# A change to a kernel

A Trainium2 kernel in raw Bass for eight cores. Each change is traced through the code before it is run; then its result is given, and at the end why.

## The kernel

This version passes the check below. Lines that stand in the diff are not repeated here, as marked.

~~~python
from contextlib import ExitStack
import concourse.bass as bass
from concourse import mybir
ALU = mybir.AluOpType
ACT = mybir.ActivationFunctionType
AX = mybir.AxisListType
F32 = mybir.dt.float32
P = 128
LAYERS = 2
RANK = 2
CORES = 8
TB = 128
SB = 2
MATS = TB
BATCHES = TB // MATS
PIECES = 1
SIDE = 128
PAIRS = SIDE // SB
GROUP = 8
# ... lines 20 to 27 stand in the diff
PARTS = 2
PHASES = (("k", 0), ("q", 0), ("q", 1), ("k", 1))
def build(nc, x, base, q_factors, k_factors, out):
    STRIPS, HALVES = x.shape[:2]
    M = base.shape[2]
# ... lines 33 to 161 stand in the diff
            second = factor[:, :, FIRSTS:].rearrange("p r (f n) -> p r f n", f=RANK)
            eng.wait_ge(factors_loaded[b][i % DEPTH], (i // DEPTH + 1) * 16)
            if i:
                eng.wait_ge(built[b], i)
            eng.tensor_tensor(diag, same_m[:, :].rearrange("p (o n) -> p o n", o=1).broadcast_to([P, count, M]),
                              of_diag, ALU.mult).then_inc(multiplied_out[b], 1)
            eng.tensor_tensor(second, second, first, ALU.mult).then_inc(multiplied_out[b], 1)
            if kind == "q":
                eng.wait_ge(base_ready, 1)
                eng.wait_ge(multiplied_out[b], i * 2 + 1)
# ... lines 172 to 185 stand in the diff
            if kind == "k":
                return buf[:, b * GROUP_PAIRS:(b + 1) * GROUP_PAIRS, :, :]
            return buf[:, :, b * GROUP:(b + 1) * GROUP, :]
        def products(p, b):
            v = prod[:, b % SLOTS, :, :]
            if PHASES[p][0] == "k":
                return v.rearrange("p (a w) t -> p a t w", w=SB)
# ... lines 193 to 258 stand in the diff
        def _(pool):
            pool.memset(ident[:, :], 0.0).then_inc(ident_zero, 1)
            pool.wait_ge(ident_zero, 1)
# ... lines 262 to 363 stand in the diff
    from concourse.bass_utils import run_bass_kernel_spmd
    _, M, T, S = inputs["x"].shape
    E = P // M
    HALVES = T // E // TB
    STRIPS = S // CORES // SB
    arrays = [{} for _ in range(CORES)]
    nc = bacc.Bacc("TRN2", target_bir_lowering=False, num_devices=1)
    def dram(name, every):
        for core, a in enumerate(every):
            arrays[core][name] = a
        return nc.dram_tensor(name, every[0].shape, F32, kind="ExternalInput").ap()
    def layers(part):
        return np.stack([np.asarray(inputs[f"L{l}_conv_{part}"]) for l in range(LAYERS)]).squeeze()
    def own(a):
        return [np.ascontiguousarray(c) for c in a]
    xs = np.asarray(inputs["x"]).reshape(M, E, HALVES, BATCHES, MATS, CORES, STRIPS, SB)
    x = dram("x_tiles", own(xs.transpose(5, 6, 2, 3, 0, 1, 4, 7).reshape(CORES, STRIPS, HALVES, BATCHES, P, MATS, SB)))
    base = dram("base", [np.repeat(layers("w"), E, axis=1)] * CORES)
    def factors(kind):
        first = np.concatenate([layers(kind + "w1"), layers(kind + "dd")[:, :, None]], axis=2)
        second = layers(kind + "w2")
        first = first.transpose(3, 0, 1, 2)
        second = np.broadcast_to(second.reshape(1, *second.shape[:2], RANK * M), (*first.shape[:3], RANK * M))
        return np.concatenate([first, second], axis=3)
    q = factors("q").reshape(M, LAYERS, E, HALVES, PIECES, -1).transpose(1, 3, 4, 0, 2, 5)
    q_factors = dram("q_factors", [np.ascontiguousarray(q).reshape(LAYERS, HALVES, PIECES, P, -1)] * CORES)
    k = factors("k").reshape(M, LAYERS, CORES, STRIPS, PIECES, -1).transpose(2, 1, 3, 4, 0, 5)
    k_factors = dram("k_factors", own(np.repeat(k, E, axis=4)))
    out = nc.dram_tensor("out_tiles", x.shape, F32, kind="ExternalOutput").ap()
    build(nc, x, base, q_factors, k_factors, out)
    r = run_bass_kernel_spmd(nc, arrays, core_ids=list(range(CORES)))
    ys = np.stack([r.results[c]["out_tiles"] for c in range(CORES)])
    ys = ys.reshape(CORES, STRIPS, HALVES, BATCHES, M, E, MATS, SB).transpose(4, 5, 2, 3, 6, 0, 1, 7)
    return np.ascontiguousarray(ys).reshape(1, M, T, S)
~~~

## The check

Each version is built for the chip and then run in the instruction-level simulator with its race detector on. The run must end, and the outputs must be finite and agree with the reference within bounds. A version can fail by a data race, a semaphore race, a deadlock, NaN or inf, wrong values, a read of memory that it has not written, or a refusal by the build. The simulator fills memory that was never written with NaN and refuses most reads of bytes that still belong to an earlier tile. The race detector takes semaphore waits and drains, with what follows from them, as order. Queue order serves between TensorE's matmuls and transposes, except in the row-tile case below; on another engine it does not order a compute instruction's write after an earlier compute instruction's read, whatever the distance. It also counts as data races, when nothing orders them, two engines on one PSUM bank and 32-partition quadrant, reads included; two matmuls from different row tiles of one tiling mode into one bank and quadrant; and two Pool instructions in which different Q7 cores both read or both write the same 16 partitions, the cores being counted from each operand's start partition. A wait on an engine's compute instruction covers its earlier compute instructions. Most reads of SBUF or PSUM bytes last written under another tensor's name are refused, padding included.

## Change 1, to the kernel above

~~~diff
--- before.py
+++ after.py
@@ -20,8 +20,11 @@
 GROUPS = SIDE // GROUP
 GROUP_PAIRS = GROUP // SB
 SLOTS = 4
-ROUNDS = GROUPS // SLOTS
-PIECE = 2 * GROUP
+ROUND = GROUP * SLOTS
+ROUNDS = SIDE // ROUND
+RINGS = 2
+STAGES = 8
+AHEAD = STAGES - RINGS
 FIRSTS = RANK + 1
 DEPTH = 3
 WARMUPS = 9
@@ -33,129 +36,82 @@
     FACTORS = FIRSTS + RANK * M
     E = P // M
     BLOCKS = STRIPS // PAIRS
-    CL = BLOCKS * SIDE
     TILES = [(h, bl) for h in range(HALVES) for bl in range(BLOCKS)]
+    STEPS = [(tile, p, r) for tile in range(len(TILES)) for p in range(len(PHASES)) for r in range(ROUNDS)]
     assert x.shape[2] == 1 and TB == SIDE
-    def pieces(kind, layer, which):
-        return [(kind, layer, which, range(n, n + PIECE)) for n in range(0, SIDE, PIECE)]
-    k00, k01, k10, k11 = (pieces("k", l, bl) for l in range(LAYERS) for bl in range(BLOCKS))
-    q00, q10 = pieces("q", 0, 0), pieces("q", 1, 0)
-    k00[:1] = [("k", 0, 0, range(GROUP)), ("k", 0, 0, range(GROUP, PIECE))]
-    dve_builds = {"start": k00[:1]}
-    pool_builds = {"start": k00[1:2]}
-    def at(builds, tile, phase, *by_round):
-        for r, some in enumerate(by_round):
-            builds[tile, phase, r] = list(some)
-    at(dve_builds, 0, 0, [k00[2], k00[3], k00[4], k00[5], k00[6]], [], [q00[1], q00[2], k00[7], k00[8]], [q00[3], q00[4]])
-    at(pool_builds, 0, 0, [], [q00[0]], [], [])
-    at(dve_builds, 0, 1, [q00[5]], [q00[7]], [q10[0], k10[0]], [k10[1]])
-    at(pool_builds, 0, 1, [q00[6]], [], [q10[1], q10[2], q10[3]], [k10[2]])
-    at(dve_builds, 0, 2, [q10[4]], [q10[6], k10[3], k10[4]], [q10[7], k10[6], k10[7]], [k01[0], k01[1]])
-    at(pool_builds, 0, 2, [q10[5]], [k10[5]], [], [])
-    at(dve_builds, 0, 3, [k01[2]], [k01[3]], [k01[5]], [k01[6]])
-    at(pool_builds, 0, 3, [], [k01[4]], [], [k01[7]])
-    for bl in range(1, BLOCKS):
-        for p in (1, 2):
-            at(pool_builds, bl, p, *([piece] for piece in pieces("k", 1, bl)[(p - 1) * ROUNDS:p * ROUNDS]))
-    for h in range(1, HALVES):
-        q0, q1 = pieces("q", 0, h), pieces("q", 1, h)
-        at(dve_builds, h * BLOCKS - 1, 2, q0[:2], q0[2:4], q0[4:6], q0[6:])
-        at(dve_builds, h * BLOCKS, 1, q1[:1], q1[1:2], q1[2:3], q1[3:4])
-        at(dve_builds, h * BLOCKS, 2, q1[4:6], q1[6:])
-    other_spreaders = {
-        (0, 0, 0): ("dve", "pool", "dve", "act"),
-        (0, 0, 1): ("pool", "pool", "pool", "act"),
-        (0, 1, 2): ("act", "act", "act", "act"),
-        (0, 2, 0): ("pool", "act", "act", "act"),
-    }
-    def in_order(builds):
-        return [p for k in sorted(builds, key=lambda k: (-1,) if k == "start" else k) for p in builds[k]]
-    dve_order, pool_order = in_order(dve_builds), in_order(pool_builds)
-    def built_in(tile):
-        keys = [(tile, p, r) for p in range(len(PHASES)) for r in range(ROUNDS)]
-        return [piece for k in keys for builds in (dve_builds, pool_builds) for piece in builds.get(k, ())]
+    def table_of(step):
+        tile, p, r = STEPS[step]
+        kind, layer = PHASES[p]
+        return kind, layer, TILES[tile][kind == "k"], r
+    first_step = {}
+    for step in range(len(STEPS)):
+        first_step.setdefault(table_of(step), step)
+    fresh = [step for step in range(len(STEPS)) if first_step[table_of(step)] == step]
+    again = [step for step in range(len(STEPS)) if step not in fresh]
+    whole, early, late = range(ROUND), range(ROUND // 2), range(ROUND // 2, ROUND)
+    dve_steps = (1, 3)
+    items = {"dve": [(0, early)] + [(step, whole) for step in dve_steps]}
+    items["pool"] = [(0, late)] + [(step, whole) for step in fresh if step and step not in dve_steps]
     with ExitStack() as ctx:
         def sb(name, shape):
             return ctx.enter_context(nc.sbuf_tensor(name, shape, F32))
         def sem(name):
             return ctx.enter_context(nc.semaphore(name))
         tiles_sb = [sb(f"tile{h}", [P, PAIRS, SIDE, SB]) for h in range(2)]
-        q_table = sb("q_table", [P, LAYERS, SIDE, M])
-        k_table = sb("k_table", [P, LAYERS, CL, M])
-        ring = sb("ring", [P, SLOTS, GROUP, P])
+        ring = sb("ring", [P, RINGS, ROUND, M, E])
+        table = sb("table", [P, STAGES, ROUND, M])
         ident = sb("ident", [P, P])
         same_e = sb("same_e", [P, E])
         same_m = sb("same_m", [P, M])
         base_sb = sb("base_sb", [P, LAYERS, M])
-        factors = {b: sb(f"{b}_factors", [P, DEPTH, PIECE, FACTORS]) for b in ("dve", "pool")}
-        diags = {b: sb(f"{b}_diag", [P, PIECE, M]) for b in ("dve", "pool")}
+        factors = {b: sb(f"{b}_factors", [P, DEPTH, ROUND, FACTORS]) for b in items}
+        diags = {b: sb(f"{b}_diag", [P, ROUND, M]) for b in items}
+        tables = nc.dram_tensor("tables", [len(fresh), P, ROUND, M], F32).ap()
         prod = ctx.enter_context(nc.psum_tensor("prod", [P, SLOTS, GROUP, P], F32))
         base_loaded = sem("base_loaded")
         x_loaded = [sem(f"x_loaded{c}") for c in range(GROUPS)]
         stored = [sem(f"stored{c}") for c in range(GROUPS)]
-        factors_loaded = {b: [sem(f"{b}_factors_loaded{i}") for i in range(DEPTH)] for b in ("dve", "pool")}
+        factors_loaded = {b: [sem(f"{b}_factors_loaded{i}") for i in range(DEPTH)] for b in items}
         ident_zero = sem("ident_zero")
         ident_ready = sem("ident_ready")
         masks_ready = sem("masks_ready")
         base_ready = sem("base_ready")
         warmed = sem("warmed")
-        multiplied_out = {b: sem(f"{b}_multiplied_out") for b in ("dve", "pool")}
-        summed = {b: sem(f"{b}_summed") for b in ("dve", "pool")}
-        built = {b: sem(f"{b}_built") for b in ("dve", "pool")}
-        filled = [sem(f"filled{s}") for s in range(SLOTS)]
+        multiplied_out = {b: sem(f"{b}_multiplied_out") for b in items}
+        summed = {b: sem(f"{b}_summed") for b in items}
+        built = {b: sem(f"{b}_built") for b in items}
+        saved = [sem(f"saved{i}") for i in range(STAGES)]
+        reloaded = [sem(f"reloaded{i}") for i in range(STAGES)]
+        filled = {b: [sem(f"{b}_filled{i}") for i in range(RINGS)] for b in ("dve", "act")}
+        first_filled = {b: sem(f"{b}_first_filled") for b in filled}
         multiplied = sem("multiplied")
         act_evac = sem("act_evac")
         dve_evac = sem("dve_evac")
         part_multiplied = sem("part_multiplied")
         part_added = sem("part_added")
-        def batch(tile, p, b):
+        def group(tile, p, b):
             return (tile * len(PHASES) + p) * GROUPS + b
         def evacuated(tile, p, b):
             return (act_evac, dve_evac)[p % 2], (tile * 2 + p // 2) * GROUPS + b + 1
-        def fills(tile, p, r):
-            return (tile * len(PHASES) + p) * ROUNDS + r + 1
-        def piece_of(tile, p, r, s):
-            kind, layer = PHASES[p]
-            which = TILES[tile][kind == "k"]
-            first = (r * SLOTS + s) * GROUP
-            return next(x for x in dve_order + pool_order if x[:3] == (kind, layer, which) and first in x[3])
-        def piece_built(piece):
-            b, order = ("dve", dve_order) if piece in dve_order else ("pool", pool_order)
-            return built[b], order.index(piece) + 1
-        def entries(kind, layer, which, those):
-            first = those.start + (which * SIDE if kind == "k" else 0)
-            return (q_table if kind == "q" else k_table)[:, layer, first:first + len(those), :]
-        def spreader(tile, p, r, s):
-            if (tile, p, r) == (0, 0, 0):
-                return ("dve", "dve", "pool", "act")[s]
-            if (tile, p, r) in other_spreaders:
-                return other_spreaders[tile, p, r][s]
-            if s < 2:
-                return "pool"
-            return "dve" if s == 2 and (r == 0 or p % 2 == 0) else "act"
-        def ready_to_spread(eng, tile, p, r, s):
-            g = batch(tile, p, r * SLOTS + s)
-            eng.wait_ge(*piece_built(piece_of(tile, p, r, s)))
-            if g >= SLOTS:
-                eng.wait_ge(multiplied, g - SLOTS + 1)
-        def to_spread(tile, p, r, s):
-            first = (r * SLOTS + s) * GROUP
-            src = entries(*piece_of(tile, p, r, s)[:3], range(first, first + GROUP))
-            return src, ring[:, s, :, :].rearrange("p j (n e) -> p j n e", e=E)
-        def spread(eng, tile, p, r, s):
-            shape = [P, GROUP, M, E]
-            ready_to_spread(eng, tile, p, r, s)
-            src, dst = to_spread(tile, p, r, s)
-            eng.tensor_tensor(dst, src.rearrange("p j (n o) -> p j n o", o=1).broadcast_to(shape),
-                              same_e[:, :].rearrange("p (a b e) -> p a b e", a=1, b=1).broadcast_to(shape),
-                              ALU.mult).then_inc(filled[s], 1)
-        def slots_of(name, tile, p, r):
-            return [s for s in range(SLOTS) if spreader(tile, p, r, s) == name]
-        def make(eng, b, order, piece):
-            kind, layer, which, those = piece
-            i, count = order.index(piece), len(those)
-            sums = sum(2 if o[0] == "q" else 1 for o in order[:i])
-            table, diag = entries(*piece), diags[b][:, :count, :]
+        def spreader(step):
+            return "dve" if step and STEPS[step - 1][1] % 2 == 0 else "act"
+        def filled_by(step):
+            b = spreader(step)
+            those = [s for s in range(step + 1) if s % RINGS == step % RINGS and spreader(s) == b]
+            return filled[b][step % RINGS], len(those)
+        def built_by(step, those):
+            b = "dve" if (step, those) in items["dve"] else "pool"
+            return built[b], items[b].index((step, those)) + 1
+        def slot_count(some, step):
+            return sum(s % STAGES == step % STAGES and s <= step for s in some)
+        def saved_by(step):
+            return saved[step % STAGES], slot_count(fresh, step) * 16
+        def make(eng, b, i):
+            step, those = items[b][i]
+            kind, layer = table_of(step)[:2]
+            count = len(those)
+            sums = sum(2 if table_of(o)[0] == "q" else 1 for o, _ in items[b][:i])
+            entries, diag = table[:, step % STAGES, those.start:those.stop, :], diags[b][:, :count, :]
             factor = factors[b][:, i % DEPTH, :count, :]
             first = factor[:, :, :RANK].rearrange("p r (f o) -> p r f o", o=1).broadcast_to([P, count, RANK, M])
             of_diag = factor[:, :, RANK:FIRSTS].broadcast_to([P, count, M])
@@ -172,14 +128,25 @@
                 eng.tensor_tensor(diag, diag, base_sb[:, layer, :].rearrange("p (o n) -> p o n", o=1).broadcast_to(
                     [P, count, M]), ALU.add).then_inc(summed[b], 1)
                 sums += 1
-                if which:
-                    tile = which * BLOCKS - 1
-                    for s in range(SLOTS):
-                        eng.wait_ge(filled[s], fills(tile, PHASES.index((kind, layer)), (those.stop - 1) // (SLOTS * GROUP)))
+            if step >= STAGES:
+                eng.wait_ge(*filled_by(step - STAGES))
+                if step - STAGES in fresh:
+                    eng.wait_ge(*saved_by(step - STAGES))
             eng.wait_ge(multiplied_out[b], i * 2 + 2)
-            eng.tensor_tensor(table, second[:, :, 0, :], second[:, :, 1, :], ALU.add).then_inc(summed[b], 1)
+            eng.tensor_tensor(entries, second[:, :, 0, :], second[:, :, 1, :], ALU.add).then_inc(summed[b], 1)
             eng.wait_ge(summed[b], sums + 1)
-            eng.tensor_tensor(table, table, diag, ALU.add).then_inc(built[b], 1)
+            eng.tensor_tensor(entries, entries, diag, ALU.add).then_inc(built[b], 1)
+        def ready_to_spread(eng, step, those):
+            if step >= RINGS:
+                tile, p, r = STEPS[step - RINGS]
+                eng.wait_ge(multiplied, group(tile, p, r * SLOTS + SLOTS - 1) + 1)
+            if step in fresh:
+                eng.wait_ge(*built_by(step, those))
+            else:
+                eng.wait_ge(reloaded[step % STAGES], slot_count(again, step) * 16)
+        def to_spread(step, those, e):
+            return (ring[:, step % RINGS, those.start:those.stop, :, e],
+                    table[:, step % STAGES, those.start:those.stop, :])
         def tile_of(tile, p, b):
             kind, layer = PHASES[p]
             buf = tiles_sb[(tile + 1 - layer) % 2]
@@ -193,66 +160,89 @@
             return v.rearrange("p t (a w) -> p a t w", w=SB)
         part_pairs = GROUP_PAIRS // PARTS
         def in_parts(tile, p, b):
-            return batch(tile, p, b) >= batch(len(TILES), 0, 0) - SLOTS
+            return group(tile, p, b) >= group(len(TILES), 0, 0) - SLOTS
         def parts_of(b):
             first = (b - (GROUPS - SLOTS)) * PARTS + 1
             return [(first + i, slice(i * part_pairs, (i + 1) * part_pairs)) for i in range(PARTS)]
         block = ctx.enter_context(nc.Block())
         @block.sync
         def _(sp):
-            loads = {"dve": 0, "pool": 0}
             def strips(of, tile, those):
                 h, bl = TILES[tile]
                 first = bl * PAIRS
                 return of[first + those.start:first + those.stop, h, 0, :, :, :].rearrange("a p t w -> p a t w")
             def load_x(tile, c):
-                sp.dma_start(tiles_sb[tile % 2][:, c * GROUP_PAIRS:(c + 1) * GROUP_PAIRS, :, :],
-                             strips(x, tile, slice(c * GROUP_PAIRS, (c + 1) * GROUP_PAIRS))
-                             ).then_inc(x_loaded[c], 16)
-            def load_factors(b, piece):
-                kind, layer, which, those = piece
-                i, count = loads[b], len(those)
-                assert (dve_order, pool_order)[b == "pool"][i] == piece
-                loads[b] += 1
+                those = slice(c * GROUP_PAIRS, (c + 1) * GROUP_PAIRS)
+                sp.dma_start(tiles_sb[tile % 2][:, those, :, :], strips(x, tile, those)).then_inc(x_loaded[c], 16)
+            def store(tile, c):
+                first = c * GROUP_PAIRS
+                if not in_parts(tile, 3, c):
+                    sp.wait_ge(*evacuated(tile, 3, c))
+                    sp.dma_start(strips(out, tile, slice(first, first + GROUP_PAIRS)), tile_of(tile, 3, c)
+                                 ).then_inc(stored[c], 16)
+                    return
+                for n, part in parts_of(c):
+                    sp.wait_ge(part_added, n)
+                    sp.dma_start(strips(out, tile, slice(first + part.start, first + part.stop)),
+                                 tile_of(tile, 3, c)[:, part, :, :]).then_inc(stored[c], 16)
+            def load_factors(b, i):
+                step, those = items[b][i]
+                kind, layer, which, r = table_of(step)
                 if i >= DEPTH:
                     sp.wait_ge(built[b], i - DEPTH + 1)
-                dst = factors[b][:, i % DEPTH, :count, :].rearrange("p r f -> p (r f)")
+                dst = factors[b][:, i % DEPTH, :len(those), :].rearrange("p r f -> p (r f)")
+                first = r * ROUND + those.start
                 if kind == "q":
-                    src = q_factors[layer, which, 0][:, those.start * FACTORS:those.stop * FACTORS]
+                    src = q_factors[layer, which, 0][:, first * FACTORS:(first + len(those)) * FACTORS]
                 else:
-                    first = (which * SIDE + those.start) // SB
-                    src = k_factors[layer, first:first + count // SB, 0, :, :].rearrange("a p f -> p a f")
+                    first = (which * SIDE + first) // SB
+                    src = k_factors[layer, first:first + len(those) // SB, 0, :, :].rearrange("a p f -> p a f")
                     dst = dst.rearrange("p (a f) -> p a f", f=SB * FACTORS)
                 sp.dma_start(dst, src).then_inc(factors_loaded[b][i % DEPTH], 16)
-            def load(*what):
-                for v in what:
-                    if isinstance(v, int):
-                        load_x(0, v)
-                    else:
-                        load_factors("dve" if v in dve_order else "pool", v)
-            load(k00[0], k00[1], 0, k00[2], k00[3], 1, 2, 3, 4, k00[4], 5, k00[5], k00[6])
+            def save(step):
+                for those in (early, late) if step == 0 else (whole,):
+                    sp.wait_ge(*built_by(step, those))
+                sp.dma_start(tables[fresh.index(step)], table[:, step % STAGES, :, :]
+                             ).then_inc(saved[step % STAGES], 16)
+            def reload(step):
+                sp.wait_ge(*filled_by(step - STAGES))
+                if step - STAGES in fresh:
+                    sp.wait_ge(*saved_by(step - STAGES))
+                origin = first_step[table_of(step)]
+                sp.wait_ge(*saved_by(origin))
+                sp.dma_start(table[:, step % STAGES, :, :], tables[fresh.index(origin)]
+                             ).then_inc(reloaded[step % STAGES], 16)
+            load_factors("dve", 0)
+            load_factors("pool", 0)
+            load_x(0, 0)
+            load_factors("dve", 1)
+            load_x(0, 1)
+            load_factors("pool", 1)
+            load_x(0, 2)
             sp.dma_start(base_sb[:, :, :], base.rearrange("l p n -> p l n")).then_inc(base_loaded, 16)
-            load(q00[0], 6, 7, q00[1], q00[2], 8, 9, 10, k00[7], k00[8], 11, 12, 13, q00[3], 14, 15, q00[4],
-                 q00[5], q00[6], q00[7], q10[0], k10[0], q10[1], q10[2], q10[3], k10[1], k10[2], q10[4],
-                 q10[5], q10[6], k10[3], k10[4], k10[5], q10[7], k10[6], k10[7], k01[0], k01[1], k01[2],
-                 k01[3], k01[4], k01[5], k01[6], k01[7])
-            for tile in range(len(TILES)):
-                for c in range(GROUPS):
-                    if tile + 1 < len(TILES):
-                        sp.wait_ge(multiplied, batch(tile, 3, c) + 1)
-                        load_x(tile + 1, c)
-                    if not in_parts(tile, 3, c):
-                        sp.wait_ge(*evacuated(tile, 3, c))
-                        sp.dma_start(strips(out, tile, slice(c * GROUP_PAIRS, (c + 1) * GROUP_PAIRS)),
-                                     tile_of(tile, 3, c)).then_inc(stored[c], 16)
-                        continue
-                    for n, part in parts_of(c):
-                        sp.wait_ge(part_added, n)
-                        first = c * GROUP_PAIRS
-                        sp.dma_start(strips(out, tile, slice(first + part.start, first + part.stop)),
-                                     tile_of(tile, 3, c)[:, part, :, :]).then_inc(stored[c], 16)
-                for piece in built_in(tile + 1):
-                    load(piece)
+            load_x(0, 3)
+            load_factors("dve", 2)
+            load_x(0, 4)
+            load_factors("pool", 2)
+            for c in range(5, 9):
+                load_x(0, c)
+            load_factors("pool", 3)
+            for c in range(9, GROUPS):
+                load_x(0, c)
+            for step, (tile, p, r) in enumerate(STEPS):
+                if step in fresh:
+                    save(step)
+                later = step + AHEAD
+                if later in again:
+                    reload(later)
+                elif (later, whole) in items["pool"] and items["pool"].index((later, whole)) > DEPTH:
+                    load_factors("pool", items["pool"].index((later, whole)))
+                if p == 3:
+                    for c in range(r * SLOTS, (r + 1) * SLOTS):
+                        if tile + 1 < len(TILES):
+                            sp.wait_ge(multiplied, group(tile, p, c) + 1)
+                            load_x(tile + 1, c)
+                        store(tile, c)
             for c in range(GROUPS):
                 sp.wait_ge(stored[c], (len(TILES) + (PARTS - 1) * in_parts(len(TILES) - 1, 3, c)) * 16)
         @block.gpsimd
@@ -262,102 +252,104 @@
             pool.affine_select(out=ident[:, :], in_=ident[:, :], compare_op=ALU.not_equal, fill=1.0,
                                base=0, pattern=[[-1, P]], channel_multiplier=1).then_inc(ident_ready, 1)
             pool.wait_ge(masks_ready, 2)
-            def builds(key):
-                for piece in pool_builds.get(key, ()):
-                    make(pool, "pool", pool_order, piece)
-            builds("start")
-            for tile in range(len(TILES)):
-                for p in range(len(PHASES)):
-                    for r in range(ROUNDS):
-                        for s in slots_of("pool", tile, p, r):
-                            spread(pool, tile, p, r, s)
-                        builds((tile, p, r))
+            for i in range(len(items["pool"])):
+                make(pool, "pool", i)
         @block.vector
         def _(dve):
+            def spread(step, those, es):
+                ready_to_spread(dve, step, those)
+                for e in es:
+                    dst, src = to_spread(step, those, e)
+                    last = dve.tensor_scalar(dst, src, same_e[:, e:e + 1], None, ALU.mult)
+                last.then_inc(first_filled["dve"] if those == early else filled["dve"][step % RINGS], 1)
+            def evacuate(tile, p, b):
+                there = tile_of(tile, p, b)
+                if in_parts(tile, p, b):
+                    for n, part in parts_of(b):
+                        dve.wait_ge(part_multiplied, n)
+                        dve.tensor_tensor(there[:, part, :, :], products(p, b)[:, part, :, :], there[:, part, :, :],
+                                          ALU.add).then_inc(part_added, 1)
+                    return
+                dve.wait_ge(multiplied, group(tile, p, b) + 1)
+                dve.tensor_tensor(there, products(p, b), there, ALU.add).then_inc(dve_evac, 1)
             dve.wait_ge(ident_ready, 1)
             dve.tensor_reduce(same_m[:, :], ident[:, :].rearrange("p (m e) -> p m e", e=E), AX.X, ALU.add
                               ).then_inc(masks_ready, 1)
             dve.tensor_reduce(same_e[:, :], ident[:, :].rearrange("p (m e) -> p e m", e=E), AX.X, ALU.add
                               ).then_inc(masks_ready, 1)
             dve.wait_ge(masks_ready, 2)
-            def builds(key):
-                for piece in dve_builds.get(key, ()):
-                    make(dve, "dve", dve_order, piece)
-            def evacuate(tile, p, b):
-                there = tile_of(tile, p, b)
-                if in_parts(tile, p, b):
-                    for n, part in parts_of(b):
-                        dve.wait_ge(part_multiplied, n)
-                        dve.tensor_tensor(there[:, part, :, :], products(p, b)[:, part, :, :], there[:, part, :, :], ALU.add
-                                          ).then_inc(part_added, 1)
-                    return
-                dve.wait_ge(multiplied, batch(tile, p, b) + 1)
-                dve.tensor_tensor(there, products(p, b), there, ALU.add).then_inc(dve_evac, 1)
-            builds("start")
-            for tile in range(len(TILES)):
-                for p in range(0, len(PHASES), 2):
-                    for r in range(ROUNDS):
-                        for s in slots_of("dve", tile, p, r):
-                            spread(dve, tile, p, r, s)
-                        builds((tile, p, r))
-                        if (tile, p, r) == (0, 0, 0):
-                            dve.wait_ge(base_loaded, 16)
-                            dve.tensor_tensor(base_sb[:, :, :], base_sb[:, :, :],
-                                              same_m[:, :].rearrange("p (o n) -> p o n", o=1).broadcast_to([P, LAYERS, M]),
-                                              ALU.add).then_inc(base_ready, 1)
-                    for s in slots_of("dve", tile, p + 1, 0):
-                        spread(dve, tile, p + 1, 0, s)
-                    dve.wait_ge(*evacuated(tile, p, GROUPS - 1))
-                    for r in range(ROUNDS):
-                        builds((tile, p + 1, r))
-                        for s in range(SLOTS):
-                            evacuate(tile, p + 1, r * SLOTS + s)
+            make(dve, "dve", 0)
+            spread(0, early, range(E // 2))
+            for step, (tile, p, r) in enumerate(STEPS):
+                if step + 1 in dve_steps:
+                    make(dve, "dve", dve_steps.index(step + 1) + 1)
+                if p % 2 == 0:
+                    spread(step + 1, whole, range(E))
+                if step == 0:
+                    dve.wait_ge(base_loaded, 16)
+                    dve.tensor_tensor(base_sb[:, :, :], base_sb[:, :, :],
+                                      same_m[:, :].rearrange("p (o n) -> p o n", o=1).broadcast_to([P, LAYERS, M]),
+                                      ALU.add).then_inc(base_ready, 1)
+                if p % 2:
+                    if r == 0:
+                        dve.wait_ge(*evacuated(tile, p - 1, GROUPS - 1))
+                    for s in range(SLOTS):
+                        evacuate(tile, p, r * SLOTS + s)
         @block.scalar
         def _(act):
+            def spread(step, those, es):
+                ready_to_spread(act, step, those)
+                for e in es:
+                    dst, src = to_spread(step, those, e)
+                    last = act.activation(dst, src, ACT.Copy, scale=same_e[:, e:e + 1])
+                last.then_inc(first_filled["act"] if those == early else filled["act"][step % RINGS], 1)
             def evacuate(tile, p, b):
                 if p == 0 and tile:
                     act.wait_ge(stored[b], tile * 16)
-                act.wait_ge(multiplied, batch(tile, p, b) + 1)
+                act.wait_ge(multiplied, group(tile, p, b) + 1)
                 act.activation(tile_of(tile, p, b), products(p, b), ACT.Copy).then_inc(act_evac, 1)
             act.wait_ge(masks_ready, 2)
-            act.activation(ring[:, SLOTS - 1, 0, :1], same_e[:, :1], ACT.Copy).then_inc(warmed, 1)
+            act.activation(ring[:, 1, 0, :1, 0], same_e[:, :1], ACT.Copy).then_inc(warmed, 1)
             act.wait_ge(warmed, 1)
-            for tile in range(len(TILES)):
-                for p in range(len(PHASES)):
-                    for r in range(ROUNDS):
-                        for s in slots_of("act", tile, p, r):
-                            ready_to_spread(act, tile, p, r, s)
-                            src, dst = to_spread(tile, p, r, s)
-                            for e in range(E):
-                                last = act.activation(dst[:, :, :, e], src, ACT.Copy, scale=same_e[:, e:e + 1])
-                            last.then_inc(filled[s], 1)
-                        if p % 2 == 0:
-                            for s in range(SLOTS):
-                                evacuate(tile, p, r * SLOTS + s)
+            spread(0, early, range(E // 2, E))
+            spread(0, late, range(E))
+            for step, (tile, p, r) in enumerate(STEPS):
+                if p % 2 == 0:
+                    for s in range(SLOTS):
+                        evacuate(tile, p, r * SLOTS + s)
+                elif step + 1 < len(STEPS):
+                    spread(step + 1, whole, range(E))
         @block.tensor
         def _(pe):
             pe.wait_ge(ident_ready, 1)
             for j in range(WARMUPS):
                 pe.matmul(prod[:, SLOTS - 1, j % GROUP, :], ident[:, :], ident[:, :], start=True, stop=True)
-            for tile in range(len(TILES)):
-                for p, (kind, layer) in enumerate(PHASES):
-                    src = tiles_sb[(tile + layer) % 2]
-                    for b in range(GROUPS):
-                        s, g = b % SLOTS, batch(tile, p, b)
-                        pe.wait_ge(filled[s], fills(tile, p, b // SLOTS))
-                        if g >= SLOTS:
-                            pe.wait_ge(*evacuated(*divmod((g - SLOTS) // GROUPS, len(PHASES)), (g - SLOTS) % GROUPS))
-                        if p == 0:
-                            pe.wait_ge(x_loaded[b], tile * 16 + 16)
-                        if p == 2:
-                            pe.wait_ge(*evacuated(tile, 1, b))
-                        for j in range(b * GROUP, (b + 1) * GROUP):
-                            cols = src[:, j // SB, :, j % SB] if kind == "k" else src[:, :, j, :]
-                            last = pe.matmul(prod[:, s, j % GROUP, :], ring[:, s, j % GROUP, :], cols, start=True, stop=True)
-                            if in_parts(tile, p, b) and (j + 1) % (part_pairs * SB) == 0:
-                                last.then_inc(part_multiplied, 1)
-                        if not in_parts(tile, p, b):
-                            last.then_inc(multiplied, 1)
+            for step, (tile, p, r) in enumerate(STEPS):
+                kind, layer = PHASES[p]
+                src = tiles_sb[(tile + layer) % 2]
+                for s in range(SLOTS):
+                    b = r * SLOTS + s
+                    g = group(tile, p, b)
+                    if step == 0 and s == 0:
+                        pe.wait_ge(first_filled["dve"], 1)
+                        pe.wait_ge(first_filled["act"], 1)
+                    elif s == 0 or (step == 0 and s * GROUP == late.start):
+                        pe.wait_ge(*filled_by(step))
+                    if g >= SLOTS:
+                        pe.wait_ge(*evacuated(*divmod((g - SLOTS) // GROUPS, len(PHASES)), (g - SLOTS) % GROUPS))
+                    if p == 0:
+                        pe.wait_ge(x_loaded[b], tile * 16 + 16)
+                    if p == 2:
+                        pe.wait_ge(*evacuated(tile, 1, b))
+                    for j in range(GROUP):
+                        at = b * GROUP + j
+                        cols = src[:, at // SB, :, at % SB] if kind == "k" else src[:, :, at, :]
+                        last = pe.matmul(prod[:, s, j, :], ring[:, step % RINGS, s * GROUP + j, :, :].rearrange(
+                            "p n e -> p (n e)"), cols, start=True, stop=True)
+                        if in_parts(tile, p, b) and (j + 1) % (part_pairs * SB) == 0:
+                            last.then_inc(part_multiplied, 1)
+                    if not in_parts(tile, p, b):
+                        last.then_inc(multiplied, 1)
 def kernel(**inputs):
     import numpy as np
     import concourse.bacc as bacc
~~~

### Trace

1. Hunks in order.
 - Constants: ROUND=32, ROUNDS=4, RINGS=2, STAGES=8, AHEAD=6. PIECE is gone.
 - Setup: piece schedules give way to STEPS, `table_of`, `fresh`/`again`, `items`. q_table and k_table become `table` (8 stages). `ring` becomes 2×32×M×E, factors and diags double, and DRAM `tables` is new. New semaphores are `saved`, `reloaded`, `filled[b][i]` and `first_filled`.
 - `make`: writes a stage of `table`, with reuse waits on the spread and save of step-8.
 - Spread: one instruction per e, on DVE or ACT only.
 - SP: new initial loads, then `save`, `reload`, factor loads and stores per step.
 - Pool: only makes. DVE and ACT: loops by step; ACT's warm-up writes `ring[:, 1, 0, :1, 0]`.
 - PE: waits once per step on the ring half, twice at step 0.

2. Space. The old four-way unpack of `pieces("k", l, bl)` fixes BLOCKS=2. M is not printed, so M=16 is taken as a trial. Old bytes per partition: tiles 131072, q_table 16384, k_table 32768, ring 16384, small tensors 736, factors 13440, diags 2048, total 212832. New: 131072 + ring 32768 + table 16384 + 736 + factors 2·3·32·35·4=26880 + diags 4096 = 211936. That is below the old total and below about 208 KiB. M=32 would already have overflowed the old version, and a smaller M only shrinks the new total. PSUM is unchanged. This closes.

3. Steps. With HALVES=2 as a trial there are 4 tiles and 64 steps. Fresh are 0-19, 28-31 and 36-43; the rest are reloads. `spreader(step)` gives DVE when STEPS[step-1] has an even phase: step 0 ACT, 1-4 DVE, 5-8 ACT, 9-12 DVE, 13-16 ACT. The DVE loop spreads step+1 for `p % 2 == 0`, ACT does so for odd p; these agree. The last trip, step 63 with p=3, is stopped by `elif step + 1 < len(STEPS)`.

4. Step 0 halves. DVE fills early with e below E/2 and increments `first_filled["dve"]`. ACT fills early with the other e, incrementing `first_filled["act"]`, then late, bringing `filled["act"][0]` to 1. PE waits on both firsts at s=0, and at s=2 (2·8 = late.start 16) on `filled_by(0)`, which is (act[0], 1). Sources: both early spreads wait built dve ≥ 1, late waits built pool ≥ 1. Every byte is written before it is read.

5. Ring reuse. Step 2 (DVE, ring 0) waits `multiplied` ≥ group(0,0,3)+1 = 4, so PE's reads of step 0 are done, and through PE's waits ACT's writes too. Step 5 (ACT, ring 1) waits for step 3's groups, 16. Middle step 25 waits for step 23. All these apply only under `if step >= RINGS`. Steps 0 and 1 have no such wait, so what touched ring half 1 before step 1?

6. ACT begins:
 `act.wait_ge(masks_ready, 2)`
 `act.activation(ring[:, 1, 0, :1, 0], same_e[:, :1], ACT.Copy).then_inc(warmed, 1)`
 This writes one fp32 per partition at ring half 1, entry 0, n=0, e=0. The first filler of half 1 is step 1, on DVE (step 3 above). It writes `ring[:, 1, 0:32, :, e]`; its e=0 instruction covers entry 0, n=0, e=0, the same four bytes. Is the pair ordered?

7. DVE's waits up to that write: `ident_ready`; `masks_ready` ≥ 2 (its own increments); make 0: factors_loaded dve[0] ≥ 16, multiplied_out, summed; spread(0, early): built dve ≥ 1; make 1: factors_loaded dve[1] ≥ 16, built dve ≥ 1, multiplied_out, summed; spread(1): `built_by(1, whole)` = built dve ≥ 2. The omitted part of `make` ends in the q branch; the printed lines of the k path name no ACT semaphore. The semaphore list offers only `warmed`, `act_evac`, `first_filled["act"]` and `filled["act"]` from ACT.

8. Could SP carry the order? `load_factors("dve", 0)` and `load_factors("dve", 1)` have i < DEPTH and wait for nothing; the load_x between them waits for nothing. Those DMAs therefore say nothing about ACT. `warmed` is awaited only by `act.wait_ge(warmed, 1)`. In the other direction ACT waits only for the masks before warming up, and DVE's masks precede spread(1) by a long way. Neither write is ordered before the other. The big-picture page of the Trainium skill says the engines run in parallel and that unsynchronised access to the same memory is a hazard. In the old version slot 3 was first filled by ACT itself, behind `warmed`, so this change moved the filler to another engine.

9. Table reuse. Step 8 on Pool writes stage 0 after `filled_by(0)` = act[0] ≥ 1 and `saved[0]` ≥ 16. DVE also read the early half of stage 0. Step 8 is a q table, so Pool waited `base_ready` ≥ 1, incremented by DVE after spread(0). This closes. Step 28 on Pool reuses stage 4 of step 20, waits for its spread, and step 20 was a reload whose landing its spread awaited.

10. DRAM. `reload(20)` is issued at step 14: it waits for step 12's spread, saved[4] for step 12, and `saved_by(4)`. Writes precede reads. Each `saved[i]` has one save in flight, since the next save follows a build that waited for it or a reload that did. `reloaded[i]` is likewise gated by the previous spread.

11. Deadlock. Pool items 0-3 are loaded up front (item 3 waits built pool ≥ 1); at step 0 item 4 (step 6) waits built pool ≥ 2, which needs nothing later from SP. Pool's step 4 needs `base_ready`, issued by DVE in iteration 0 after spread(1). Reloads at step+6 wait for the spread of step-2. Stores at phase 3 follow PE and DVE, whose tables lie up to six steps ahead. No cycle appears.

12. Operands. `tensor_scalar` with the `same_e[:, e:e+1]` pointer and `activation` with a per-partition scale keep partition dim 0; every [P, 32, M] pair matches. The matmul's stationary view merges contiguous n and e to 128 columns. PSUM slot s spans banks 2s and 2s+1, and its evacuation waits are as before.

13. Weighing. The space, stages, DRAM and semaphore counts hold up. One fault remains, certain on every schedule because no wait joins the pair: ACT's warm-up write to ring half 1 against DVE's first spread of step 1. It comes at the beginning of the run. In timing the warm-up would most likely land first and leave values right, but between two engines the race detector takes only semaphore waits and drains, with what follows from them, as order. The forecast is a data race on `ring`.

Verdict before the run: it fails with a data race (chance of passing: 4 in 100).

### Result

The version failed with a data race.

~~~text
RaceCondition: Single-core race (core 0)
WRITE(ring) without proper synchronization with prior op WRITE(ring) which is Activation instruction #1, but this WRITE is only synchronized with Activation instructions through #0.
Prior Instruction I-1519 : ACT Activation wait:S[masks_ready]>=2 out=[dt.float32@ring_set+4096:[[8192, 128], [8, 1]]] in=[dt.float32@same_e_set:[[8, 128], [1, 1]], 0, 1, 0] func=ActivationFunctionType.Copy  update:S[warmed]++1
Current Instruction I-916 : DVE TensorScalarPtr wait:S[dve_built]>=2 out=[dt.float32@ring_set+4096:[[8192, 128], [8, 512]]] in=[dt.float32@table_set+512:[[4096, 128], [1, 512]], dt.float32@same_e_set:[[8, 128], [1, 1]]] op0=AluOpType.mult reverse0=False op1=AluOpType.bypass reverse1=False apply_transpose=False is_tensor_scalar_addr=False is_scalar_tensor_tensor=False is_tensor_tensor_scan=False negate_second_output=False 
~~~

## Trying a fix

Steps 6 to 8 found this race. Activation #1, I-1519, is the warm-up write at `ring_set+4096`; I-916 is DVE's e=0 spread of step 1 there, waiting only for `dve_built` >= 2. A warm-up target first filled by ACT itself restores the old ordering.

~~~diff
--- before.py
+++ after.py
@@ -310,5 +310,5 @@
                 act.activation(tile_of(tile, p, b), products(p, b), ACT.Copy).then_inc(act_evac, 1)
             act.wait_ge(masks_ready, 2)
-            act.activation(ring[:, 1, 0, :1, 0], same_e[:, :1], ACT.Copy).then_inc(warmed, 1)
+            act.activation(ring[:, 0, late.start, :1, 0], same_e[:, :1], ACT.Copy).then_inc(warmed, 1)
             act.wait_ge(warmed, 1)
             spread(0, early, range(E // 2, E))
~~~

Entry 16 of ring half 0 is first filled by ACT's late spread of step 0, behind `warmed` >= 1. DVE's early spread stops at entry 15, and step 2 waits for PE, which waited for ACT's fill. Sizes and counts stay the same. The remaining risk is a hidden fault, such as the DVE and ACT early spreads interleaved by e being taken as overlapping; their strided bytes are disjoint, so a pass is likely. Chance of passing: 87 in 100.

The patched version passed the check.

The run confirms that moving the warm-up write to `ring[:, 0, late.start, :1, 0]` removes the race and that no second fault was hidden behind it in the simulator; the patched version was not run on a chip. The patch cures the fault: no wait is added, and the warm-up and the rest of change 1 stay. No reported overlap came from the interleaved early spreads that the forecast named as a risk. A wait for `warmed` on DVE before its spread of step 1 would order the same pair; that was not run.

## Why change 1 failed

Scratch data written into a shared buffer counts as a write like any other: its bytes need an order with their first filler on whatever engine that runs. The rule comes from the message and the skill's overview: engines run in parallel, and only semaphores order them.

In the kernel before the change, the warm-up lay in slot 3, whose first filler was ACT itself, after `act.wait_ge(warmed, 1)`.

On a chip, a late warm-up would leave `same_e[:, 0]` in one stationary element per partition. The factor DMAs and two makes make that order unlikely. Not run.

The trace in hindsight. The forecast was right; steps 6 to 8 decided it. Step 7 has one false phrase, "The omitted part of `make`": lines 33 to 161 and 172 to 185 stand in the diff, so all of `make` is printed, and for steps 0 and 1 its k path has no ACT wait. Step 2's guess of M=16 is settled by the message: `same_e` rows of 8 give E=8, table rows of 4096 equal 8·32·16, and ring rows of 8192 equal 2·32·128. Its sums recount to 212832 and 211936. HALVES=2 in step 3 stays a guess, on which the finding does not rest. The patched version leaves `make`, `save` and `reload` as change 1 wrote them, so its pass bears out steps 9 to 11 for the simulator. For step 9 the printed code gives the same answer: Pool has already waited for `base_ready`, which DVE increments after its early spread.

To carry over. When a change moves a buffer's first fill to another engine, look for scratch or warm-up writes into that buffer, and check that a wait reaches the new filler from each of them.
